# A change to a kernel

A Trainium2 kernel in raw Bass. Each change is traced through the code before it is run; then its result is given, and at the end why.

## The inputs

The reference program's inputs, by name, type and shape:

~~~text
L0_attn_x: float32 [8, 1024, 512]
L0_attn_W_in: float32 [512, 2048]
L0_attn_conv_w: float32 [1024, 1, 4]
L0_attn_conv_b: float32 [1024]
L0_attn_W_x: float32 [1024, 33]
L0_attn_A_log: float32 [1024, 16]
L0_attn_D_param: float32 [1024]
L0_attn_dt_bias: float32 [1024]
L0_attn_W_out: float32 [1024, 512]
L0_ffn_w_gate: float32 [1408, 512]
L0_ffn_w_up: float32 [1408, 512]
L0_ffn_w_down: float32 [512, 1408]
~~~

## The kernel

This version passes the check below. Parts that the changes do not touch are left out, as marked.

~~~python
from contextlib import ExitStack
import concourse.bass as bass
from concourse import mybir
F32 = mybir.dt.float32
F32R = mybir.dt.float32r
I32 = mybir.dt.int32
ALU = mybir.AluOpType
ACT = mybir.ActivationFunctionType
AX = mybir.AxisListType
P = 128
QB = 16
EXPONENT = 0x7F800000
# ... lines 13 to 15 left out
def ident_build(pool, ident, zeroed, ready):
    pool.memset(ident[:, :], 0.0).then_inc(zeroed, 1)
    pool.wait_ge(zeroed, 1)
    pool.affine_select(out=ident[:, :], in_=ident[:, :], compare_op=ALU.not_equal, fill=1.0,
                       base=0, pattern=[[-1, P]], channel_multiplier=1).then_inc(ready, 1)
class Step:
# ... lines 22 to 26 left out
    def plus(self, d):
        return Step(self.q + (self.p + d) // 4, (self.p + d) % 4) if (self.p + d) // 4 else Step(self.q, self.p + d)
    def exists(self, count):
        return not isinstance(self.q, int) or 0 <= 4 * self.q + self.p < count
    def named(self):
        return not isinstance(self.q, int) or self.q >= 0
    def at(self, per, off):
        return self.q * (4 * per) + (self.p * per + off)
    def of_parity(self):
        return self.q * 2 + (self.p // 2 + 1)
class Quant:
# ... lines 38 to 45 left out
    def scales(self, dve, src, width, n):
# ... lines 47 to 49 left out
        last = n.plus(-len(self.small))
        if last.named():
            dve.wait_ge(self.quantised, last.at(1, 1))
# ... lines 53 to 63 left out
    def scales_beside_round(self, dve, src, width, n, width_before, before):
# ... lines 65 to 71 left out
        last = n.plus(-len(self.small))
        if last.named():
            dve.wait_ge(self.quantised, last.at(1, 1))
# ... lines 75 to 102 left out
def phase_w(nc, ctx, w_gate, w_up, w_down, conv_w, gu, wd, ident, tap_d):
    H, I = w_gate.shape[1], w_gate.shape[0]
    NI, NH = I // P, H // P
    def sb(name, shape, dt=F32):
        return ctx.enter_context(nc.sbuf_tensor(name, shape, dt))
    def sem(name):
        return ctx.enter_context(nc.semaphore(name))
# ... lines 110 to 114 left out
    ND, KC = tap_d.shape[0], tap_d.shape[2]
    taps, diag = sb("w_taps", [P, ND, KC]), [sb(f"w_diag{p}", [P, KC, P]) for p in range(2)]
    turned = [ctx.enter_context(nc.psum_tensor(f"w_turned{p}", [P, 4, P], F32)) for p in range(4)]
# ... lines 118 to 127 left out
    groups = [(s, b, min(4, st[1] // P - b)) for s, st in enumerate(steps) for b in range(0, st[1] // P, 4)]
    last_group = {s: g for g, (s, _, _) in enumerate(groups)}
    block = ctx.enter_context(nc.Block())
    @block.sync
    def _(sp):
        for s, (src, width, _, _) in enumerate(steps):
# ... lines 134 to 139 left out
            if s >= 8 and s - 8 < ND:
# ... lines 141 to 143 left out
        for p in range(2):
            sp.wait_ge(diag_stored[p], 16 * (ND // 2))
    @block.gpsimd
    def _(pool):
        ident_build(nc.gpsimd, ident, zeroed, ident_ready)
# ... lines 149 to 164 left out
    def _(dve):
        g = 0
        for s in range(len(steps) + 2):
# ... lines 168 to 175 left out
            elif s == len(steps):
                quant.round(nc.vector, steps[s - 1][1], Step.number(s - 1))
            while g < len(groups) and groups[g][0] == s - 2:
# ... lines 179 to 183 left out
    def _(act):
        for g in range(len(groups)):
            src, (hi, _) = parts(g)
            act.wait_ge(w_turned, g + 1)
            nc.scalar.activation(hi, src, ACT.Copy).then_inc(w_hi, 1)
            if g < ND:
# ... lines 190 to 193 left out
                for k in range(KC):
                    nc.scalar.activation(diag[g % 2][:, k, :], ident[:, :], ACT.Copy,
                                         scale=taps[:, g, k:k + 1]).then_inc(diag_set, 1)
    @block.tensor
    def _(pe):
        pe.wait_ge(ident_ready, 1)
        for g, (s, b, nb) in enumerate(groups):
# ... lines 201 to 203 left out
            for k in range(nb):
                last = nc.tensor.transpose(turned[g % 4][:, k, :], wq[s % 2][:, (b + k) * P:(b + k + 1) * P],
                                           ident[:, :])
            last.then_inc(w_turned, 1)
def phase_a(nc, ctx, x, gu, wd, ident, res, xnt):
    T, H = x.shape
    I = gu[0].shape[2] // 2
    KH, NI = H // P, I // P
    TILES = T // P
    CH = xnt.shape[3] // P
    JS = [(a, min(a + 512, I)) for a in range(0, I, 512)]
    TG = [(a, min(a + 4, NI)) for a in range(0, NI, 4)]
    NJ, NT = len(JS), len(TG)
    def sb(name, shape, dt=F32):
        return ctx.enter_context(nc.sbuf_tensor(name, shape, dt))
    def psum(name, shape):
        return ctx.enter_context(nc.psum_tensor(name, shape, F32))
    def sem(name):
        return ctx.enter_context(nc.semaphore(name))
# ... lines 223 to 227 left out
    xntb = sb("xntb", [P, KH, P])
    xqt = [[sb(f"xqt{p}{s}", [P, KH, P], F32R) for s in range(2)] for p in range(2)]
# ... lines 230 to 233 left out
    rt = [sb(f"rt{p}", [P, H]) for p in range(2)]
    gate = [psum(f"gate{p}", [P, 512]) for p in range(2)]
    up = [psum(f"up{p}", [P, 512]) for p in range(2)]
    turn = [psum(f"turn{p}", [P, 4, P]) for p in range(2)]
    down = [psum(f"down{p}", [P, 512]) for p in range(2)]
# ... lines 239 to 261 left out
    def turn_bank(t, k):
        return (t.p * (NT + 2) + k) % 2
    assert (NT + 2) % 2 and NT == 3
    def rows(dram, t):
        start = t.at(P, 0)
        return dram[start:start + P, :] if isinstance(start, int) else dram[bass.ds(start, P), :]
    @block.sync
    def _(sp):
        def part(t):
            ahead, turned, done, due = t.plus(2), t.plus(1), t.plus(-3), t.plus(-1)
# ... lines 272 to 275 left out
            if done.exists(TILES):
                sp.wait_ge(res_ready, done.at(1, 1))
                sp.dma_start(rows(res, done), rt[done.p % 2][:, :]).then_inc(res_stored[done.p % 2], 16)
            if due.exists(TILES):
                if due.plus(-2).exists(TILES):
                    sp.wait_ge(res_stored[due.p % 2], due.plus(-2).of_parity() * 16)
                sp.dma_start(rt[due.p % 2][:, :], rows(x, due)).then_inc(rt_loaded[due.p % 2], 16)
            if turned.exists(TILES):
                sp.wait_ge(xnt_copied, turned.at(1, 1))
                c = turned.p * P
                dest = (xnt[turned.q, :, :, c:c + P] if isinstance(turned.q, int) else
# ... lines 287 to 293 left out
    def _(dve):
# ... lines 295 to 311 left out
        def multiply(t, j):
            a, b = JS[j]
            bank = gu_bank(t, j)
            if j == 0 and t.plus(-4).exists(TILES):
                dve.wait_ge(h_turned, t.plus(-4).at(NT, NT))
            dve.wait_ge(sg_ready, t.at(NJ, j + 1))
            nc.vector.tensor_tensor(h[t.p][:, a:b], up[bank][:, 0:b - a], sg[bank][:, 0:b - a],
                                    ALU.mult).then_inc(h_ready, 1)
        def low_h(t, g):
            a, b = TG[g]
            dve.wait_ge(hq_hi, t.plus(-2).at(NT, g + 1))
            nc.vector.tensor_tensor(hqt[1][:, a:b, :], turn[turn_bank(t, g)][:, 0:b - a, :],
                                    hqt[0][:, a:b, :].bitcast(F32), ALU.subtract).then_inc(hq_lo, 1)
        def low_x(t):
# ... lines 326 to 328 left out
            nc.vector.tensor_tensor(lo[:, :, :], turn[turn_bank(t, NT + 1)][:, :, :],
                                    hi[:, :, :].bitcast(F32), ALU.subtract).then_inc(xq_lo, 1)
        def part(t):
            after, before, done = t.plus(1), t.plus(-1), t.plus(-3)
            has_h = t.plus(-2).exists(TILES)
            if done.exists(TILES):
                dve.wait_ge(rt_loaded[done.p % 2], done.of_parity() * 16)
                dve.wait_ge(down_done, done.at(1, 1))
                nc.vector.tensor_tensor(rt[done.p % 2][:, :], down[done.p % 2][:, :], rt[done.p % 2][:, :],
# ... lines 338 to 379 left out
    def _(act):
        def silu(t, j):
            a, b = JS[j]
            bank = gu_bank(t, j)
# ... lines 384 to 386 left out
            nc.scalar.activation(sg[bank][:, 0:b - a], gate[bank][:, 0:b - a], ACT.Silu).then_inc(sg_ready, 1)
        def high_h(t, g):
# ... lines 389 to 391 left out
            act.wait_ge(h_turned, t.plus(-2).at(NT, g + 1))
            nc.scalar.activation(hqt[0][:, a:b, :], turn[turn_bank(t, g)][:, 0:b - a, :],
                                 ACT.Copy).then_inc(hq_hi, 1)
        def part(t):
# ... lines 396 to 406 left out
            if after.exists(TILES):
# ... lines 408 to 410 left out
                nc.scalar.activation(xntb[:, :, :], turn[turn_bank(t, NT)][:, :, :],
                                     ACT.Copy).then_inc(xnt_copied, 1)
            if t.exists(TILES):
                silu(t, 2)
            if after.exists(TILES):
                act.wait_ge(x_turned, after.at(2, 2))
                nc.scalar.activation(xqt[after.p % 2][0][:, :, :], turn[turn_bank(t, NT + 1)][:, :, :],
                                     ACT.Copy).then_inc(xq_hi, 1)
        over_tiles(act, part, 1, 2)
    @block.tensor
    def _(pe):
        def split_product(out, pairs):
            for k, ((left_hi, left_lo), (right_hi, right_lo)) in enumerate(pairs):
                nc.tensor.matmul(out, left_hi, right_hi, start=(k == 0), stop=False)
                nc.tensor.matmul(out, left_hi, right_lo, start=False, stop=False)
                last = nc.tensor.matmul(out, left_lo, right_hi, start=False, stop=(k == len(pairs) - 1))
            return last
        def turn_blocks(bank, src, a, b):
            for k in range(a, b):
                last = nc.tensor.transpose(bank[:, k - a, :], src[:, k * P:(k + 1) * P], ident[:, :])
            return last
        def gate_up(t, j):
            a, b = JS[j]
            bank = gu_bank(t, j)
# ... lines 435 to 438 left out
            for c, out in ((a, gate), (I + a, up)):
                last = split_product(out[bank][:, 0:b - a], [
                    ([xqt[t.p % 2][s][:, k, :] for s in range(2)],
                     [gu[s][:, k, c:c + b - a] for s in range(2)]) for k in range(KH)])
            last.then_inc(gu_done, 1)
        def turn_h(t, g):
# ... lines 445 to 447 left out
            if g == 2:
                pe.wait_ge(hq_lo, two.at(NT, 1))
            elif t.exists(TILES):
                pe.wait_ge((xnt_copied, xq_lo)[g], t.at(1, 1))
            else:
                pe.wait_ge(hq_lo, two.at(NT, g - 1))
            turn_blocks(turn[turn_bank(t, g)], h[two.p], *TG[g]).then_inc(h_turned, 1)
        def turn_x(t, k):
            after, two = t.plus(1), t.plus(-2)
            pe.wait_ge(*((ln_vec, after.at(4, 4)), (q_x.quantised, after.at(1, 1)))[k])
            if two.exists(TILES):
                pe.wait_ge(hq_lo, two.at(NT, 2 + k))
            elif t.exists(TILES):
                pe.wait_ge((xq_lo, xnt_copied)[k], t.at(1, 1))
            turn_blocks(turn[turn_bank(t, NT + k)], (xn, xq)[k], 0, KH).then_inc(x_turned, 1)
        def part(t):
# ... lines 464 to 479 left out
            if two.exists(TILES):
                if two.plus(-2).exists(TILES):
                    pe.wait_ge(res_ready, two.plus(-2).at(1, 1))
                pe.wait_ge(hq_lo, two.at(NT, NT))
# ... lines 484 to 487 left out
class Chunk:
# ... lines 489 to 496 left out
    def plus(self, d):
        return Chunk(self.q, self.r + d)
    def exists(self, count):
        return not isinstance(self.q, int) or 0 <= self.c < count
    def at(self, per, off):
        return self.q * (2 * per) + (self.r * per + off)
    def in_firsts(self, per, off):
        return self.q * per + (self.r // 2 * per + off)
def phase_b(nc, ctx, xnt, res, ssm_d, tap_d, ident, out, W_in, conv_w, conv_b, W_x, A_log, D_param, dt_bias, W_out):
    NC, KH, CL = xnt.shape[0], xnt.shape[2], xnt.shape[3]
    DI, NS = A_log.shape
    D = W_out.shape[1]
    ND, GD, NT, KC = DI // P, 4, CL // P, conv_w.shape[2]
    NR = 2 * NS + 1
    GW = GD * P
    SLOTS = 2 * NS
    LAG = 5
    assert ND == 2 * GD and NT == 4 and D == CL and GW == 512 and KC == 4
    def sb(name, shape, dt=F32):
        return ctx.enter_context(nc.sbuf_tensor(name, shape, dt))
    def psum(name, shape):
# ... lines 518 to 524 stand in the diff
    a_neg = sb("a_neg", [P, ND, NS])
    tap_diag = [sb(f"tap_diag{p}", [P, KC, P]) for p in range(2)]
    xb = [sb(f"xb{p}", [P, KC - 1 + CL]) for p in range(2)]
    xs = [sb(f"xs{p}", [P, CL]) for p in range(2)]
    x_in, x_z = sb("x_in", [P, KH, CL]), sb("x_z", [P, KH, CL])
    xc = sb("xc", [P, ND, CL])
    halo = sb("halo", [P, ND, KC - 1])
    dt = [sb(f"dt{g}", [P, GD, CL]) for g in range(2)]
    u = [sb(f"u{g}", [P, GD, CL]) for g in range(2)]
    acc = [sb(f"acc{g}", [P, NT, GW]) for g in range(2)]
    v = [sb(f"v{p}", [P, GD, CL]) for p in range(2)]
    h = [sb(f"hs{p}", [P, GD, CL]) for p in range(2)]
    b_rep = [sb(f"b_rep{p}", [P, CL]) for p in range(4)]
    dt_rep = sb("dt_rep", [P, CL])
    ssm_sb = sb("ssm_sb", [NR, CL])
    c_now, c_next = sb("c_now", [P, NT, NS]), sb("c_next", [P, NT, NS])
    carry = sb("carry", [P, NS, ND])
# ... lines 542 to 550 stand in the diff
    x_in_loaded, x_z_loaded = sem("x_in_loaded"), sem("x_z_loaded")
    ip_done, ip_copied, cv_done, cv_copied = sem("ip_done"), sem("ip_copied"), sem("cv_done"), sem("cv_copied")
    halo_kept, xc_ready, tap_loaded = sem("halo_kept"), sem("xc_ready"), [sem(f"tap_loaded{p}") for p in range(2)]
    ssm_done, ssm_copied, ssm_stored, dt_rep_loaded = (sem(s) for s in ("ssm_done", "ssm_copied", "ssm_stored", "dt_rep_loaded"))
    ct_done, ct_copied, c_set = sem("ct_done"), sem("ct_copied"), sem("c_set")
    sp_ops, relu_set, dt_ready, u_ready = sem("sp_ops"), sem("relu_set"), sem("dt_ready"), sem("u_ready")
    xs_ready, xd_done, acc_set = sem("xs_ready"), sem("xd_done"), sem("acc_set")
    z_done, z_copied, z_ready, y2_ready = sem("z_done"), sem("z_copied"), sem("z_ready"), sem("y2_ready")
    yt_done, yt_copied, wo_done, added = sem("yt_done"), sem("yt_copied"), sem("wo_done"), sem("added")
    rt_loaded, rt_stored = ([sem(f"{s}{p}") for p in range(2)] for s in ("rtb_loaded", "rtb_stored"))
    b_loaded = [sem(f"b_loaded{p}") for p in range(4)]
    v_ready, decay_ready, scanned, turned, summed, carried = (
        sem(s) for s in ("v_ready", "decay_ready", "scanned", "turned", "summed", "carried"))
    MM = [(0, "ip", 0), (4, "ip", 1), (7, "cv", 0), (10, "yt", 1, 0), (11, "ip", 2), (14, "cv", 1), (17, "yt", 1, 1),
          (17, "wo", 1, 0), (21, "ip", 3), (24, "cv", 2), (27, "wo", 1, 1), (30, "yt", 1, 2), (31, "cv", 3),
          (34, "xd", 1, 0), (35, "ip", 4), (38, "yt", 1, 3), (39, "wo", 1, 2), (42, "xd", 1, 1), (43, "ip", 5),
          (47, "wo", 1, 3), (50, "xd", 1, 2), (51, "xd", 1, 3), (52, "cv", 4), (54, "ip", 6), (58, "cv", 5),
          (60, "ip", 7), (64, "cv", 6), (66, "z", 0, 0), (70, "cv", 7), (72, "z", 0, 1), (76, "z", 0, 2),
          (79, "z", 0, 3), (83, "ssm"), (89, "yt", 0, 0), (90, "yt", 0, 1), (91, "wo", 0, 0), (95, "ct"),
          (95, "wo", 0, 1), (99, "yt", 0, 2), (100, "xd", 0, 0), (101, "wo", 0, 2), (104, "yt", 0, 3),
          (105, "xd", 0, 1), (106, "wo", 0, 3), (109, "xd", 0, 2), (111, "z", 1, 0), (114, "z", 1, 1),
          (118, "xd", 0, 3), (119, "z", 1, 2), (122, "z", 1, 3)]
    UNITS = {"ip": KH, "cv": KC, "z": KH, "wo": GD, "ssm": ND, "xd": 1, "yt": 1, "ct": 1}
    units_at = [[] for _ in range(4 * SLOTS)]
    place, room = 0, 1
    for i, part_ in enumerate(MM):
        for unit in range(UNITS[part_[1]]):
            while room == 0 or place < part_[0]:
                place += 1
# ... lines 580 to 586 stand in the diff
              13: [("yt", 1, 0), ("relu", 1, 1), ("exp", 1, 1)], 16: [("ip", 2), ("relu", 1, 2), ("relu", 1, 3)],
              19: [("cv", 1)], 20: [("yt", 1, 1)], 21: [("ln", 1, 0), ("ln", 1, 1)], 26: [("ip", 3)], 28: [("xs", 1, 0)],
              29: [("cv", 2)], 30: [("xs", 1, 1)], 33: [("yt", 1, 2)], 36: [("cv", 3)], 37: [("xd", 1, 0)],
              38: [("silu_xc", 0), ("silu_xc", 1), ("silu_xc", 2), ("silu_xc", 3)], 39: [("xs", 1, 2)],
              40: [("ip", 4)], 41: [("yt", 1, 3)], 42: [("xs", 1, 3)], 45: [("xd", 1, 1)],
              48: [("ip", 5)], 53: [("xd", 1, 2)], 54: [("xd", 1, 3)], 57: [("cv", 4)], 60: [("ip", 6)],
              63: [("cv", 5)], 66: [("ip", 7)], 69: [("cv", 6)], 72: [("z", 0, 0)], 75: [("cv", 7)],
              76: [("silu_xc", 4), ("silu_xc", 5), ("silu_xc", 6), ("silu_xc", 7)], 78: [("z", 0, 1)],
              81: [("z", 0, 2)], 87: [("z", 0, 3), ("silu_z", 0, 0), ("silu_z", 0, 1)], 92: [("ssm",), ("yt", 0, 0)],
              93: [("yt", 0, 1)], 96: [("xs", 0, 0)], 97: [("abs", 0, 0)],
              98: [("ct",), ("xs", 0, 1), ("abs", 0, 1)], 99: [("abs", 0, 2)], 100: [("abs", 0, 3)],
              102: [("yt", 0, 2), ("exp", 0, 0)], 103: [("xd", 0, 0), ("exp", 0, 1)], 105: [("xs", 0, 2)],
              107: [("yt", 0, 3), ("relu", 0, 0)], 108: [("xd", 0, 1)], 109: [("ln", 0, 0), ("ln", 0, 1)],
              110: [("xs", 0, 3)], 111: [("relu", 0, 1)], 112: [("xd", 0, 2)], 113: [("relu", 0, 2)],
              114: [("relu", 0, 3)], 116: [("z", 1, 0)], 120: [("z", 1, 1)], 121: [("xd", 0, 3)], 124: [("z", 1, 2)],
              127: [("z", 1, 3)]}
    DVE_AT = {21: [("add", 1, 0)], 29: [("add", 1, 1)], 42: [("add", 1, 2)], 50: [("add", 1, 3)],
              94: [("add", 0, 0)], 99: [("add", 0, 1)], 104: [("add", 0, 2)], 109: [("add", 0, 3)]}
    POOL_AT = {1: [("y2", 1, 0), ("y2", 1, 1)], 2: [("y2", 1, 2), ("y2", 1, 3)],
               6: [("sp", 1, 0), ("sp", 1, 1), ("du", 1, 0), ("du", 1, 1)], 8: [("sp", 1, 2), ("du", 1, 2)],
# ... lines 607 to 620 stand in the diff
        if what in ("abs", "exp", "ln", "relu", "sp", "du", "xs", "xd"):
            return c if g == 1 else c.plus(1)
        if what in ("wo", "yt", "y2", "silu_z", "add", "load", "store"):
            return c.plus(-1) if g == 1 else c
        return c
    def wait(eng, sem_, value):
        if not isinstance(value, int) or value > 0:
            eng.wait_ge(sem_, value)
    def over_chunks(eng, part):
        for r in (-1, 0, 1):
            part(Chunk(0, r))
        with eng.Fori(1, NC // 2 - 1) as q:
            part(Chunk(q, 0))
            part(Chunk(q, 1))
        for r in (0, 1, 2):
            part(Chunk(NC // 2 - 1, r))
    def copied_out(c, task):
        what, args = task[1], task[2:]
        o = whose(c, what, args[0] if args else None)
        if what == "ip":
            return o, ip_copied, o.at(ND, args[0] + 1)
        if what == "cv":
            return o, cv_copied, o.at(ND, args[0] + 1)
        if what in ("ssm", "ct"):
            return o, (ssm_copied if what == "ssm" else ct_copied), o.at(1, 1)
        return o, {"yt": yt_copied, "wo": added, "xd": acc_set, "z": z_copied}[what], o.at(8, 4 * args[0] + args[1] + 1)
    def token_rows(dram, c, t):
        start = c.at(CL, t * P)
        return dram[start:start + P, :] if isinstance(start, int) else dram[bass.ds(start, P), :]
    block = ctx.enter_context(nc.Block())
    @block.sync
    def _(sp):
        w_in_rows = W_in.rearrange("(k p) n -> p k n", p=P)
        for dest, src in ((tap_bias[:, :], conv_b.rearrange("(k p) -> p k", p=P)),
                          (dtb[:, :], dt_bias.rearrange("(k p) -> p k", p=P)),
                          (dpar[:, :], D_param.rearrange("(k p) -> p k", p=P)),
                          (a_neg[:, :, :], A_log.rearrange("(k p) n -> p k n", p=P)),
                          (w_x_raw[:, :, :], W_x.rearrange("(k p) n -> p k n", p=P))):
            sp.dma_start(dest, src, allow_slow_non_contiguous=True).then_inc(small_loaded, 16)
        sp.dma_start(w_in[:, :, 0:DI], w_in_rows[:, :, 0:DI]).then_inc(w_in_x_loaded, 16)
        def chunk_of(dram, c):
            return dram[c.c] if isinstance(c.q, int) else dram[bass.ds(c.c, 1)].rearrange("o p k t -> (o p) k t")
        def ssm_rows(c, a, b):
            return (ssm_d[c.c, a:b, :] if isinstance(c.q, int) else
                    ssm_d[bass.ds(c.c, 1), a:b, :].rearrange("o r t -> (o r) t"))
        def load_taps(o, i):
            wait(sp, cv_done, o.at(ND, i - 1))
            sp.dma_start(tap_diag[i % 2][:, :, :], tap_d[i]).then_inc(tap_loaded[i % 2], 16)
        sp.dma_start(x_in[:, :, :], chunk_of(xnt, Chunk(0, 0))).then_inc(x_in_loaded, 16)
# ... lines 670 to 676 stand in the diff
                wait(sp, ssm_stored, c.at(16, 16))
            row = NS + k % NS
            sp.dma_start(b_rep[k % 4][:, :], ssm_rows(c, row, row + 1).broadcast_to([P, CL])).then_inc(b_loaded[k % 4], 16)
        def move(c, what, *args):
            o = whose(c, what, *args[:1])
            if what == "tap":
                i, = args
# ... lines 684 to 689 stand in the diff
                    wait(sp, ip_done, o.at(ND, 0))
                    sp.dma_start(x_in[:, :, :], chunk_of(xnt, o)).then_inc(x_in_loaded, 16)
            elif what == "x_z":
                o = c.plus(1)
                if o.exists(NC):
                    wait(sp, z_done, o.at(8, 0))
                    sp.dma_start(x_z[:, :, :], chunk_of(xnt, o)).then_inc(x_z_loaded, 16)
            elif what == "ssm":
                if o.exists(NC):
                    wait(sp, u_ready, o.at(8, 0))
                    wait(sp, ssm_copied, o.at(1, 1))
                    sp.dma_start(ssm_rows(o, 0, NR), ssm_sb[:, :]).then_inc(ssm_stored, 16)
                    wait(sp, ssm_stored, o.at(16, 16))
                    sp.dma_start(dt_rep[:, :], ssm_rows(o, 2 * NS, NR).broadcast_to([P, CL])).then_inc(dt_rep_loaded, 16)
            elif o.exists(NC):
                g, t = args
                if what == "load":
                    wait(sp, rt_stored[t % 2], o.at(64, 32 * g + 16 * (t // 2)))
                    sp.dma_start(rt[t % 2][:, :], token_rows(res, o, t)).then_inc(rt_loaded[t % 2], 16)
                else:
                    wait(sp, added, o.at(8, 4 * g + t + 1))
                    sp.dma_start(token_rows(out if g else res, o, t), rt[t % 2][:, :]).then_inc(rt_stored[t % 2], 16)
        def part(c):
            for k in range(SLOTS):
                for what in SP_AT.get(k, ()):
                    move(c, *what)
                if k + 3 < SLOTS:
                    if c.exists(NC):
                        load_b(c, k + 3)
                elif c.plus(1).exists(NC):
                    load_b(c.plus(1), k + 3 - SLOTS)
        over_chunks(sp, part)
        for p in range(2):
            sp.wait_ge(rt_stored[p], 64 * NC)
    @block.gpsimd
    def _(pool):
        def drive(c, k):
            g = k // NS
            for j in range(GD):
                if j == 0:
                    wait(pool, b_loaded[k % 4], c.at(128, 16 * (k // 4) + 16))
                if k % NS == 0:
# ... lines 732 to 734 left out
        def extra(c, what, g, j):
            o = whose(c, what, g)
            if not o.exists(NC):
                return
            if what == "y2":
                wait(pool, z_ready, o.at(4, 2 * g + j // 2 + 1))
                wait(pool, summed, o.at(128, 64 * g + 61 + j))
                nc.gpsimd.tensor_tensor(sz[:, j, :], acc[g][:, j, :], sz[:, j, :], ALU.mult).then_inc(y2_ready, 1)
            elif what == "sp":
# ... lines 744 to 746 left out
            else:
                wait(pool, xc_ready, o.at(ND, GD * g + j + 1))
                wait(pool, dt_ready, o.at(8, 4 * g + j + 1))
                nc.gpsimd.tensor_tensor(u[g][:, j, :], dt[g][:, j, :], xc[:, GD * g + j, :], ALU.mult).then_inc(u_ready, 1)
        def part(c):
            for k in range(SLOTS):
                if c.exists(NC):
                    drive(c, k)
                for what in POOL_AT.get(k, ()):
                    extra(c, *what)
        over_chunks(pool, part)
    @block.scalar
    def _(act):
        act.wait_ge(small_loaded, 80)
        nc.scalar.activation(a_neg[:, :, :], a_neg[:, :, :], ACT.Exp).then_inc(a_exp, 1)
        def extra(c, what, *args):
            o = whose(c, what, *(args[:1] if what not in ("ip", "cv", "silu_xc") else ()))
            if not o.exists(NC):
# ... lines 765 to 771 stand in the diff
                    wait(act, halo_kept, o.in_firsts(ND, i + 1))
                    nc.scalar.activation(x[:, 0:KC - 1], halo[:, i, :], ACT.Copy)
                else:
                    nc.scalar.activation(halo[:, i, :], made[:, CL - KC + 1:CL], ACT.Copy).then_inc(halo_kept, 1)
                nc.scalar.activation(x[:, KC - 1:], made[:, :], ACT.Copy).then_inc(ip_copied, 1)
                return
            if what == "cv":
                i = args[0]
                if i % GD == 0:
                    g = i // GD
                    wait(act, u_ready, o.at(8, 4 * g - 4))
# ... lines 783 to 789 stand in the diff
                wait(act, cv_copied, o.at(ND, i + 1))
                nc.scalar.activation(xc[:, i, :], xc[:, i, :], ACT.Silu, bias=tap_bias[:, i:i + 1]).then_inc(xc_ready, 1)
                return
            if what in ("ssm", "ct"):
# ... lines 794 to 804 stand in the diff
            if what == "silu_z":
                two = sz[:, 2 * args[1]:2 * args[1] + 2, :]
                wait(act, z_copied, o.at(8, 4 * g + 2 * args[1] + 2))
                nc.scalar.activation(two, two, ACT.Silu).then_inc(z_ready, 1)
                return
            t = args[1]
# ... lines 811 to 817 stand in the diff
                wait(act, xd_done, o.at(ND, i - 1))
                nc.scalar.activation(xs[t % 2][:, :], xc[:, i, :], ACT.Copy, scale=dpar[:, i:i + 1]).then_inc(xs_ready, 1)
            elif what == "xd":
# ... lines 821 to 832 stand in the diff
                wait(act, dt_rep_loaded, o.at(16, 16))
                nc.scalar.activation(dt[g][:, t, :], dt_rep[:, :], ACT.Abs,
                                     bias=dtb[:, GD * g + t:GD * g + t + 1]).then_inc(sp_ops, 1)
            elif what == "relu":
                if t == 0:
                    wait(act, v_ready, o.at(128, 64 * g - 64))
                    wait(act, dt_rep_loaded, o.at(16, 16))
                nc.scalar.activation(u[g][:, t, :], dt_rep[:, :], ACT.Relu,
                                     bias=dtb[:, GD * g + t:GD * g + t + 1]).then_inc(relu_set, 1)
            else:
                two = dt[g][:, 2 * t:2 * t + 2, :]
                if what == "exp":
                    wait(act, sp_ops, o.at(16, 8 * g + 2 * t + 2))
                    nc.scalar.activation(two, two, ACT.Exp, scale=-1.0).then_inc(sp_ops, 1)
                else:
                    wait(act, sp_ops, o.at(16, 8 * g + 5 + t))
                    nc.scalar.activation(two, two, ACT.Ln, bias=1.0).then_inc(sp_ops, 1)
        def keep_states(c, k):
            g, s = k // NS, k % NS
            wait(act, scanned, c.at(128, 4 * k + 4))
            nc.scalar.activation(carry[:, s, GD * g:GD * g + GD], h[k % 2][:, :, CL - 1], ACT.Copy).then_inc(carried, 1)
        act.wait_ge(w_set, 1)
        def part(c):
            for n in range(4 * SLOTS):
                if c.exists(NC):
                    g, s, j = n // 64, n // 4 % NS, n % 4
# ... lines 859 to 861 left out
                    nc.scalar.activation(decay[n % 4][:, :], dt[g][:, j, :], ACT.Exp,
                                         scale=a_neg[:, GD * g + j, s:s + 1]).then_inc(decay_ready, 1)
                if n % 4 == 3:
                    kept, k = (c, n // 4 - 1) if n >= 4 else (c.plus(-1), SLOTS - 1)
                    if kept.exists(NC) and not kept.second:
                        keep_states(kept, k)
                for what in ACT_AT.get(n, ()):
                    extra(c, *what)
        over_chunks(act, part)
    @block.vector
    def _(dve):
        dve.wait_ge(small_loaded, 80)
        dve.wait_ge(a_exp, 1)
        nc.vector.tensor_scalar(a_neg[:, :, :], a_neg[:, :, :], -1.0, None, ALU.mult).then_inc(w_set, 1)
        for a, b in ((0, NS), (NS, 0), (2 * NS, 2 * NS)):
            n = NS if a < 2 * NS else 1
            nc.vector.tensor_copy(w_x[:, :, a:a + n], w_x_raw[:, :, b:b + n]).then_inc(w_set, 1)
        def extra(c, what, g, t):
            o = whose(c, what, g)
# ... lines 881 to 887 stand in the diff
            k = n // 4
            if j == 0:
                wait(dve, turned, c.at(128, 4 * (k - 2) + 4))
                if c.second and k < 2:
                    wait(dve, carried, c.in_firsts(32, 2 * NS - 1 + k))
                elif not c.second and k >= 2:
                    wait(dve, carried, c.in_firsts(32, k - 1))
            wait(dve, v_ready, c.at(128, n + 1))
            wait(dve, decay_ready, c.at(128, n + 1))
            nc.vector.tensor_tensor_scan(h[k % 2][:, j, :], decay[n % 4][:, :], v[k % 2][:, j, :],
                                         carry[:, s, GD * g + j:GD * g + j + 1] if c.second else 0.0,
                                         ALU.mult, ALU.add).then_inc(scanned, 1)
        def add_state(c, n):
            g, s, t = n // 64, n // 4 % NS, n % 4
            if s == 0:
                wait(dve, acc_set, c.at(8, 4 * g + 4))
                if g == 0 and t == 0:
                    wait(dve, c_set, c.at(1, 1))
# ... lines 906 to 912 stand in the diff
            for n in range(4 * SLOTS):
                before, m = (c, n - LAG) if n >= LAG else (c.plus(-1), n + 4 * SLOTS - LAG)
                if c.exists(NC):
                    scan(c, n)
                if before.exists(NC):
                    add_state(before, m)
                if n == LAG - 1 and c.exists(NC):
                    wait(dve, summed, c.at(128, 0))
                    wait(dve, ct_copied, c.at(1, 1))
                    nc.vector.tensor_copy(c_now[:, :, :], c_next[:, :, :]).then_inc(c_set, 1)
                for what in DVE_AT.get(n, ()):
                    extra(c, *what)
        over_chunks(dve, part)
    @block.tensor
    def _(pe):
        pe.wait_ge(w_in_x_loaded, 16)
        def products(c, n, unit):
            task = MM[n]
            what, args = task[1], task[2:]
            o = whose(c, what, *(args[:1] if what not in ("ip", "cv") else ()))
# ... lines 933 to 944 stand in the diff
                    wait(pe, x_in_loaded, o.at(16, 16))
                made, done = nc.tensor.matmul(bank[:, :], w_in[:, k, i * P:(i + 1) * P], x_in[:, k, :],
                                              start=first, stop=last), ip_done
            elif what == "cv":
                i, k = args[0], unit
                if first:
                    wait(pe, tap_loaded[i % 2], o.at(64, 16 * (i // 2) + 16))
                    wait(pe, ip_copied, o.at(ND, i + 1))
                tap = KC - 1 - k
                skip = 0 if o.second else k
                made, done = nc.tensor.matmul(bank[:, skip:], tap_diag[i % 2][:, tap, :], xb[i % 2][:, tap + skip:tap + CL],
                                              start=first, stop=last), cv_done
            elif what == "z":
                (g, t), k = args, unit
                if first:
                    if isinstance(c.q, int) and c.c == 0 and (g, t) == (0, 0):
                        pe.wait_ge(w_in_z_loaded, 16)
                    wait(pe, x_z_loaded, o.at(16, 16))
                made, done = nc.tensor.matmul(bank[:, :], x_z[:, k, t * P:(t + 1) * P],
                                              w_in[:, k, DI + g * GW:DI + (g + 1) * GW],
                                              start=first, stop=last), z_done
            elif what == "ssm":
                if first and isinstance(c.q, int) and c.c == -1:
                    pe.wait_ge(w_set, 4)
                wait(pe, xc_ready, o.at(ND, unit + 1))
                made, done = nc.tensor.matmul(bank[0:NR, :], w_x[:, unit, :], xc[:, unit, :],
                                              start=first, stop=last), ssm_done
            elif what == "ct":
                wait(pe, ssm_copied, o.at(1, 1))
                for t in range(NT):
                    made, done = nc.tensor.matmul(bank[:, t * NS:(t + 1) * NS], ssm_sb[0:NS, t * P:(t + 1) * P],
                                                  ident[0:NS, 0:NS], start=True, stop=True), ct_done
            elif what == "xd":
                g, j = args
                wait(pe, xs_ready, o.at(ND, GD * g + j + 1))
                for t in range(NT):
                    made, done = nc.tensor.transpose(bank[:, t * P:(t + 1) * P], xs[j % 2][:, t * P:(t + 1) * P],
                                                     ident[:, :]), xd_done
            elif what == "yt":
                g, t = args
                wait(pe, y2_ready, o.at(8, 4 * g + t + 1))
                for j in range(GD):
                    made, done = nc.tensor.transpose(bank[:, j * P:(j + 1) * P], sz[:, t, j * P:(j + 1) * P],
                                                     ident[:, :]), yt_done
# ... lines 989 to 1007 stand in the diff
                before, m = (c, n - 4) if n >= 4 else (c.plus(-1), n + 4 * SLOTS - 4)
                if before.exists(NC):
                    turn_states(before, m)
                for i, unit in units_at[n]:
                    products(c, i, unit)
        over_chunks(pe, part)
def program(nc, x, W_in, conv_w, conv_b, W_x, A_log, D_param, dt_bias, W_out, w_gate, w_up, w_down, out):
    T, H = x.shape
    I = w_gate.shape[0]
    CL = 512
    res = nc.dram_tensor("res_d", [T, H], F32, kind="Internal").ap()
    xnt = nc.dram_tensor("xnt_d", [T // CL, P, H // P, CL], F32, kind="Internal").ap()
    ssm = nc.dram_tensor("ssm_d", [T // CL, 2 * A_log.shape[1] + 1, CL], F32, kind="Internal").ap()
    tap = nc.dram_tensor("tap_d", [conv_w.shape[0] // P, P, conv_w.shape[2], P], F32, kind="Internal").ap()
    with ExitStack() as whole:
        ident = whole.enter_context(nc.sbuf_tensor("ident", [P, P], F32))
        with ExitStack() as ffn:
            gu = [ffn.enter_context(nc.sbuf_tensor(f"gu{s}", [P, H // P, 2 * I], F32R)) for s in range(2)]
            wd = [ffn.enter_context(nc.sbuf_tensor(f"wd{s}", [P, I // P, H], F32R)) for s in range(2)]
            with ExitStack() as ctx:
                phase_w(nc, ctx, w_gate, w_up, w_down, conv_w, gu, wd, ident, tap)
            with ExitStack() as ctx:
                phase_a(nc, ctx, x, gu, wd, ident, res, xnt)
        with ExitStack() as ctx:
            phase_b(nc, ctx, xnt, res, ssm, tap, ident, out, W_in, conv_w, conv_b, W_x, A_log, D_param, dt_bias, W_out)
_INS = ['L0_attn_x', 'L0_attn_W_in', 'L0_attn_conv_w', 'L0_attn_conv_b', 'L0_attn_W_x', 'L0_attn_A_log',
        'L0_attn_D_param', 'L0_attn_dt_bias', 'L0_attn_W_out', 'L0_ffn_w_gate', 'L0_ffn_w_up', 'L0_ffn_w_down']
def kernel(**inputs):
# ... lines 1036 to 1039 left out
    arrays, args = {}, []
    for name in _INS:
        a = np.ascontiguousarray(inputs[name])
        arrays[f"in_{name}"] = a
        args.append(nc.dram_tensor(f"in_{name}", a.shape, mybir.dt.from_np(a.dtype), kind="ExternalInput").ap())
    shape = inputs['L0_attn_x'].shape
    out = nc.dram_tensor("out_0", shape, F32, kind="ExternalOutput").ap()
    args[0] = args[0].rearrange("b l d -> (b l) d")
    program(nc, *args, out.rearrange("b l d -> (b l) d"))
    r = run_bass_kernel_spmd(nc, [arrays], core_ids=[0])
    return r.results[0]["out_0"]
~~~

## The check

Each version is built for the chip and then run in the instruction-level simulator with its race detector on. The run must end, and the outputs must be finite and agree with the reference within bounds. A version can fail by a data race, a semaphore race, a deadlock, NaN or inf, wrong values, a read of memory that it has not written, or a refusal by the build. The simulator fills memory that was never written with NaN and refuses most reads of bytes that still belong to an earlier tile.

## Change 1, to the kernel above

~~~diff
--- before.py
+++ after.py
@@ -518,7 +518,7 @@
         return ctx.enter_context(nc.psum_tensor(name, shape, F32))
     def sem(name):
         return ctx.enter_context(nc.semaphore(name))
-    w_in, w_out = sb("w_in", [P, KH, 2 * DI]), sb("w_out", [P, ND, D])
+    w_in, w_out = sb("w_in", [P, KH, 2 * DI]), sb("w_out", [P, GD, D])
     w_x_raw = sb("w_x_raw", [P, ND, NR])
     w_x = sb("w_x", [P, ND, NR])
     tap_bias, dtb, dpar = sb("tap_bias", [P, ND]), sb("dtb", [P, ND]), sb("dpar", [P, ND])
@@ -542,9 +542,10 @@
     sz = sb("sz", [P, NT, GW])
     yt = [sb(f"yt{p}", [P, GD, P]) for p in range(2)]
     rt = [sb(f"rtb{p}", [P, D]) for p in range(2)]
-    decay = [psum(f"decay{p}", [P, CL]) for p in range(4)]
-    ht = [psum(f"ht{p}", [P, GD, P]) for p in range(2)]
+    decay = [sb(f"decay{p}", [P, CL]) for p in range(4)]
+    ht = [psum(f"ht{p}", [P, GD, P]) for p in range(4)]
     mm = [psum(f"mm{p}", [P, 512]) for p in range(2)]
+    tt = [psum(f"tt{p}", [P, 512]) for p in range(2)]
     small_loaded, w_in_x_loaded, w_in_z_loaded, w_out_loaded = (
         sem(s) for s in ("small_loaded", "w_in_x_loaded", "w_in_z_loaded", "w_out_loaded"))
     a_exp, w_set = sem("a_exp"), sem("w_set")
@@ -580,7 +581,9 @@
                 room = (4 * (place + 1)) // 3 - (4 * place) // 3
             units_at[place].append((i, unit))
             room -= 1
-    assert len(MM) % 2 == 0 and room >= 0
+    turns = [m[1] in ("xd", "yt") for m in MM]
+    place_of = {m[1:]: sum(turns[n] == turns[i] for i in range(n)) for n, m in enumerate(MM)}
+    assert sum(turns) % 2 == 0 and len(MM) % 2 == 0 and room >= 0
     ACT_AT = {4: [("silu_z", 1, 0), ("silu_z", 1, 1)],
               6: [("ip", 0), ("abs", 1, 0)], 7: [("abs", 1, 1)], 8: [("abs", 1, 2)], 9: [("ip", 1), ("abs", 1, 3)],
               10: [("exp", 1, 0)], 12: [("cv", 0), ("relu", 1, 0)],
@@ -607,14 +610,20 @@
                9: [("sp", 1, 3), ("du", 1, 3)], 22: [("y2", 0, 0), ("y2", 0, 1)], 23: [("y2", 0, 2), ("y2", 0, 3)],
                29: [("sp", 0, 0), ("du", 0, 0)], 30: [("sp", 0, 1), ("du", 0, 1)],
                31: [("sp", 0, 2), ("sp", 0, 3), ("du", 0, 2), ("du", 0, 3)]}
-    SP_AT = {2: [("load", 1, 0), ("load", 1, 1)], 5: [("tap", 2)], 7: [("tap", 3)], 8: [("store", 1, 0)],
+    SP_AT = {2: [("w_out", 1), ("load", 1, 0), ("load", 1, 1)], 5: [("tap", 2)], 7: [("tap", 3)], 8: [("store", 1, 0)],
              9: [("store", 1, 1), ("load", 1, 2)], 10: [("tap", 4), ("load", 1, 3)], 11: [("tap", 5)], 13: [("store", 1, 2)],
-             15: [("store", 1, 3)], 16: [("tap", 6)], 17: [("tap", 7), ("x_in",)], 19: [("tap", 0)],
+             15: [("store", 1, 3), ("w_out", 0)], 16: [("tap", 6)], 17: [("tap", 7), ("x_in",)], 19: [("tap", 0)],
              20: [("load", 0, 0), ("load", 0, 1)], 21: [("tap", 1)], 23: [("ssm",)], 25: [("store", 0, 0)],
              26: [("store", 0, 1), ("load", 0, 2)], 27: [("load", 0, 3)], 28: [("store", 0, 2)], 29: [("store", 0, 3)],
              31: [("x_z",)]}
     def bank_of(*task):
-        return next(n for n, m in enumerate(MM) if m[1:] == task) % 2
+        return (tt if task[0] in ("xd", "yt") else mm)[place_of[task] % 2]
+    def two_before(c, n):
+        same, left = turns[n], 2
+        while left:
+            n, c = (n - 1, c) if n else (len(MM) - 1, c.plus(-1))
+            left -= turns[n] == same
+        return c, MM[n]
     def whose(c, what, g=None):
         if what in ("ip", "cv", "ssm", "ct", "silu_xc"):
             return c.plus(1)
@@ -670,7 +679,7 @@
         for i in range(2):
             load_taps(Chunk(0, 0), i)
         sp.dma_start(w_in[:, :, DI:2 * DI], w_in_rows[:, :, DI:2 * DI]).then_inc(w_in_z_loaded, 16)
-        sp.dma_start(w_out[:, :, :], W_out.rearrange("(k p) n -> p k n", p=P)).then_inc(w_out_loaded, 16)
+        w_out_rows = W_out.rearrange("(k p) n -> p k n", p=P)
         def load_b(c, k):
             wait(sp, v_ready, c.at(128, 4 * (k - 4) + 4))
             if k % 4 == 0 or k < 3:
@@ -684,6 +693,12 @@
                 o = c.plus(1 if i >= 2 else 2)
                 if o.exists(NC):
                     load_taps(o, i)
+            elif what == "w_out":
+                g, = args
+                o = c.plus(-g)
+                if o.exists(NC):
+                    wait(sp, wo_done, o.at(8, 4 * g))
+                    sp.dma_start(w_out[:, :, :], w_out_rows[:, GD * g:GD * g + GD, :]).then_inc(w_out_loaded, 16)
             elif what == "x_in":
                 o = c.plus(2)
                 if o.exists(NC):
@@ -765,7 +780,7 @@
                 return
             if what == "ip":
                 i = args[0]
-                x, made = xb[i % 2], mm[bank_of("ip", i)]
+                x, made = xb[i % 2], bank_of("ip", i)
                 wait(act, cv_done, o.at(ND, i - 1))
                 wait(act, ip_done, o.at(ND, i + 1))
                 if o.second:
@@ -783,7 +798,7 @@
                     wait(act, xs_ready, o.at(8, 4 * g - 4))
                     wait(act, ssm_done, o.at(1, 0))
                 wait(act, cv_done, o.at(ND, i + 1))
-                nc.scalar.activation(xc[:, i, :], mm[bank_of("cv", i)][:, :], ACT.Copy).then_inc(cv_copied, 1)
+                nc.scalar.activation(xc[:, i, :], bank_of("cv", i)[:, :], ACT.Copy).then_inc(cv_copied, 1)
                 return
             if what == "silu_xc":
                 i = args[0]
@@ -794,11 +809,11 @@
                 if what == "ssm":
                     wait(act, ssm_stored, o.at(16, 0))
                     wait(act, ssm_done, o.at(1, 1))
-                    nc.scalar.activation(ssm_sb[:, :], mm[bank_of("ssm")][0:NR, :], ACT.Copy).then_inc(ssm_copied, 1)
+                    nc.scalar.activation(ssm_sb[:, :], bank_of("ssm")[0:NR, :], ACT.Copy).then_inc(ssm_copied, 1)
                 else:
                     wait(act, c_set, o.at(1, 0))
                     wait(act, ct_done, o.at(1, 1))
-                    nc.scalar.activation(c_next[:, :, :], mm[bank_of("ct")][:, 0:NT * NS].rearrange("p (t s) -> p t s", t=NT),
+                    nc.scalar.activation(c_next[:, :, :], bank_of("ct")[:, 0:NT * NS].rearrange("p (t s) -> p t s", t=NT),
                                          ACT.Copy).then_inc(ct_copied, 1)
                 return
             g = args[0]
@@ -811,7 +826,7 @@
             if what == "z":
                 wait(act, yt_done, o.at(8, 4 * g))
                 wait(act, z_done, o.at(8, 4 * g + t + 1))
-                nc.scalar.activation(sz[:, t, :], mm[bank_of("z", g, t)][:, :], ACT.Copy).then_inc(z_copied, 1)
+                nc.scalar.activation(sz[:, t, :], bank_of("z", g, t)[:, :], ACT.Copy).then_inc(z_copied, 1)
             elif what == "xs":
                 i = GD * g + t
                 wait(act, xc_ready, o.at(ND, i + 1))
@@ -821,12 +836,12 @@
                 wait(act, y2_ready, o.at(8, 4 * g - 4))
                 wait(act, xd_done, o.at(8, 4 * g + t + 1))
                 nc.scalar.activation(acc[g][:, :, t * P:(t + 1) * P],
-                                     mm[bank_of("xd", g, t)][:, :].rearrange("p (t d) -> p t d", t=NT),
+                                     bank_of("xd", g, t)[:, :].rearrange("p (t d) -> p t d", t=NT),
                                      ACT.Copy).then_inc(acc_set, 1)
             elif what == "yt":
                 wait(act, wo_done, o.at(8, 4 * g + t - 1))
                 wait(act, yt_done, o.at(8, 4 * g + t + 1))
-                nc.scalar.activation(yt[t % 2][:, :, :], mm[bank_of("yt", g, t)][:, :].rearrange("p (j d) -> p j d", j=GD),
+                nc.scalar.activation(yt[t % 2][:, :, :], bank_of("yt", g, t)[:, :].rearrange("p (j d) -> p j d", j=GD),
                                      ACT.Copy).then_inc(yt_copied, 1)
             elif what == "abs":
                 wait(act, decay_ready, o.at(128, 64 * g - 64))
@@ -881,7 +896,7 @@
             if o.exists(NC):
                 wait(dve, rt_loaded[t % 2], o.at(64, 32 * g + 16 * (t // 2) + 16))
                 wait(dve, wo_done, o.at(8, 4 * g + t + 1))
-                nc.vector.tensor_tensor(rt[t % 2][:, :], mm[bank_of("wo", g, t)][:, :], rt[t % 2][:, :],
+                nc.vector.tensor_tensor(rt[t % 2][:, :], bank_of("wo", g, t)[:, :], rt[t % 2][:, :],
                                         ALU.add).then_inc(added, 1)
         def scan(c, n):
             g, s, j = n // 64, n // 4 % NS, n % 4
@@ -906,7 +921,7 @@
             else:
                 wait(dve, summed, c.at(128, n - 3))
             wait(dve, turned, c.at(128, n + 1))
-            nc.vector.scalar_tensor_tensor(out=acc[g][:, t, :], in0=ht[n % 2][:, :, :].rearrange("p j d -> p (j d)"),
+            nc.vector.scalar_tensor_tensor(out=acc[g][:, t, :], in0=ht[n % 4][:, :, :].rearrange("p j d -> p (j d)"),
                                            scalar=c_now[:, t, s:s + 1], in1=acc[g][:, t, :],
                                            op0=ALU.mult, op1=ALU.add).then_inc(summed, 1)
         def part(c):
@@ -933,12 +948,11 @@
             if not o.exists(NC):
                 return
             if unit == 0:
-                for back in range(n - 2, -len(MM) - 1, -2):
-                    owner, sem_, value = copied_out(c if back >= 0 else c.plus(-1), MM[back % len(MM)])
-                    if owner.exists(NC):
-                        wait(pe, sem_, value)
-                        break
-            bank, first, last = mm[n % 2], unit == 0, unit == UNITS[what] - 1
+                earlier, had = two_before(c, n)
+                owner, sem_, value = copied_out(earlier, had)
+                if owner.exists(NC):
+                    wait(pe, sem_, value)
+            bank, first, last = bank_of(*task[1:]), unit == 0, unit == UNITS[what] - 1
             if what == "ip":
                 i, k = args[0], unit
                 if first:
@@ -989,19 +1003,18 @@
             else:
                 (g, t), j = args, unit
                 if first:
-                    if isinstance(c.q, int) and c.c == 0 and (g, t) == (0, 0):
-                        pe.wait_ge(w_out_loaded, 16)
+                    wait(pe, w_out_loaded, o.at(32, 16 * g + 16))
                     wait(pe, yt_copied, o.at(8, 4 * g + t + 1))
-                made, done = nc.tensor.matmul(bank[:, :], yt[t % 2][:, j, :], w_out[:, GD * g + j, :],
+                made, done = nc.tensor.matmul(bank[:, :], yt[t % 2][:, j, :], w_out[:, j, :],
                                               start=first, stop=last), wo_done
             if last:
                 made.then_inc(done, 1)
         def turn_states(c, n):
             k, t = n // 4, n % 4
             wait(pe, scanned, c.at(128, 4 * k + 4))
-            wait(pe, summed, c.at(128, n - 1))
+            wait(pe, summed, c.at(128, n - 3))
             for j in range(GD):
-                last = nc.tensor.transpose(ht[n % 2][:, j, :], h[k % 2][:, j, t * P:(t + 1) * P], ident[:, :])
+                last = nc.tensor.transpose(ht[n % 4][:, j, :], h[k % 2][:, j, t * P:(t + 1) * P], ident[:, :])
             last.then_inc(turned, 1)
         def part(c):
             for n in range(4 * SLOTS):
~~~

### Trace

1. The hunks, in order.
 - `w_out` shrinks from `[P, ND, D]` to `[P, GD, D]`.
 - `decay[4]` moves from PSUM to SBUF; `ht` grows from 2 to 4 banks; `tt[2]` is new in PSUM.
 - `turns`, `place_of` and an assertion are added.
 - `SP_AT` gains `("w_out", 1)` at slot 2 and `("w_out", 0)` at slot 15.
 - `bank_of` now returns a tensor; `two_before` is new.
 - The single `w_out` load becomes a `move` task that waits on `wo_done`.
 - The ACT and DVE readers take `bank_of(...)` directly.
 - `add_state` and `turn_states` use `ht[n % 4]`, and the PE wait becomes `n - 3`.
 - PE `products`: the backward search for an existing owner becomes one `two_before` lookup.
 - `wo` waits on `w_out_loaded` at `o.at(32, 16 * g + 16)` and indexes `w_out[:, j, :]`.

2. Space. PSUM before: 4 + 2 + 2 = 8 banks. After: `ht` 4, `mm` 2, `tt` 2 = 8, each tile 512 fp32 = 2 KiB. SBUF per partition: `w_out` falls from 8·512·4 = 16384 to 8192 bytes, and `decay` adds 4·2048 = 8192. The net is 0, so space closes.

3. `decay` in SBUF. ACT writes it and DVE reads it in `tensor_tensor_scan` after `decay_ready`. Both engines may access SBUF. The tile index `n % 4` is unchanged, so the reuse distance is unchanged. Start partitions are all 0.

4. `ht` with four banks. PE writes `ht[n % 4]` after `summed >= 128c + n - 3`. That count means `add_state` n-4 is finished, and n-4 is the previous user of the bank. DVE reads after `turned >= n + 1`. This closes.

5. `w_out` reload. For chunk 0, slot 15 loads half 0 with `wo_done >= 0`, and `w_out_loaded` becomes 16. PE `wo 0 0` waits for 16. At c=1, slot 2 has o=0 and waits `wo_done >= 4`; the load brings 32, and `wo 1 0` waits for 32. At c=1, slot 15 waits `wo_done >= 8`; `wo 1 3` belongs to place 47 and is not held by anything from slot 15 of SP. Two loads are never in flight together, because each `wo_done` count needs the `wo` products that waited for the earlier load. No semaphore race and no cycle appears here.

6. Places. MM has 50 entries, of which 16 are `xd` or `yt` and 34 are others, so both parities carry across chunks. The others in order are: ip0 0, ip1 1, cv0 2, ip2 3, cv1 4, wo10 5, ip3 6, cv2 7, wo11 8, cv3 9, ip4 10, wo12 11, ip5 12, wo13 13, cv4 14, ip6 15, cv5 16, ip7 17, cv6 18, z00 19, cv7 20, z01 21, z02 22, z03 23, ssm 24, wo00 25, ct 26, wo01 to wo03 27 to 29, z10 to z13 30 to 33. The keys are unique, and `bank_of("ssm")` finds `("ssm",)`.

7. Middle chunk. All owners exist, so each first unit waits for the copy of the product two places earlier in its own pool, which is the bank's previous user. At n=0 the walk wraps with `c.plus(-1)`. This closes.

8. Edge chunk c = -1. Here `z` has owner -1 and `wo` has owner -1 or -2; neither exists. `ip`, `cv`, `ssm`, `ct` have owner 0 and run. The removed loop went on backwards until an owner existed; the new code waits for nothing when `two_before` names a missing one. Does each such product find another wait?
 - cv2 (7): `two_before` is wo10, missing. The bank's last real user is ip2 (3). The wait `ip_copied >= 3` for cv2's own input covers it.
 - ip4 (10): wo11 is missing; the last user is ip3 (6). PE already waited `ip_copied >= 4` for cv3.
 - ip6 (15): wo13 is missing, and so is wo12; the last user is cv3 (9). PE waited `ip_copied >= 5` for cv4. ACT copies ip4 at slot 40, after `silu_xc` 3 at slot 38, which waits `cv_copied >= 4`. Covered.

9. ssm (24) at c = -1. The walk from n=32 meets z03 (n=31), then z02 (n=30), and returns `(c, z02)`. Its owner is chunk -1, `exists` is false, and there is no wait. The bank is `mm[24 % 2]` = `mm[0]`. The last real user of `mm[0]` is cv7, place 20 (n=28 less 8 turns). Its reader is ACT at slot 75: `nc.scalar.activation(xc[:, i, :], bank_of("cv", i)[:, :], ACT.Copy)`, after `cv_done >= 8`.

10. What else could hold ssm unit 0 until that copy is finished? Its waits are `pe.wait_ge(w_set, 4)`, set early by DVE, and `wait(pe, xc_ready, o.at(ND, unit + 1))`, which is `xc_ready >= 1`. `silu_xc` 0 to 3 run at ACT slot 38, before ip4 is copied at slot 40, so `xc_ready` is already at 4 when PE comes to cv7. Only unit 4 asks for `xc_ready >= 5`, which lies behind the cv7 copy. Between cv7 and ssm on PE stand z01, z02 and z03, which return at once; `turn_states` does not run, since its chunk is -1 or lower.

11. So PE issues the last cv7 matmul and then ssm units 0 to 3 with `start=True` into `bank[0:NR, :]` of `mm[0]`, while ACT may only begin reading that bank once cv7 has raised `cv_done`. Nothing orders the ACT read before the PE write. The Trainium skill's PSUM page says that a TensorE write and a ScalarE read on one bank and quadrant together raise `PSUM_COLLISION`, and the bytes overlap as well. In the simulator the unordered accesses come first.

12. Remaining places. ct (26) has `two_before` ssm, which exists. ip0 of the next chunk (`mm[0]`, last user ct) finds z12 missing, but xd01 earlier on PE waits `xs_ready >= 2`, and ACT issues xs01 after the ct copy at slot 98. In `tt`, xd03 follows xd01. At c=0, xd10 (place 3) finds yt11 missing; its wait on `xs_ready >= 5` refers to an ACT instruction issued after the xd03 copy. These are weaker, in ACT queue order, and none is met earlier.

13. Weighing. Space, the `w_out` halves, and `ht` hold. The lost search past missing owners leaves ssm at c = -1 unguarded against the ACT copy of cv7 in `mm[0]`. The gap is there on every schedule and is met in the first pass over the chunks. The forecast is a data race on a PSUM bank.

Verdict before the run: it fails with a data race (chance of passing: 4 in 100).

### Result

The version failed with a data race.

~~~text
PsumBankConflict: PSUM bank conflict (core 0): Activation READ(mm0) and the earlier PE WRITE(mm0) both use PSUM bank 4, partitions 0-31, and nothing orders them: the earlier instruction is PE instruction #8136 and engine Activation is only synchronized with PE instructions through #8132.
Prior Instruction I-18251 :  PE Matmult wait:S[xc_ready]>=4 out=[dt.float32@mm0_set:[[512, 33], [1, 512]]] in=[dt.float32@xc_set+1536:[[4096, 128], [1, 512]], dt.float32@w_x_set+99:[[264, 128], [1, 33]]] start_tensor_calc=False stop_tensor_calc=False tile_size=(128, 64) tile_position=(0, 0) 
Current Instruction I-8669 : ACT Activation wait:S[cv_done]>=8 out=[dt.float32@xc_set+3584:[[4096, 128], [1, 512]]] in=[dt.float32@mm0_set:[[512, 128], [1, 512]], 0, 1, 0] func=ActivationFunctionType.Copy  update:S[cv_copied]++1
~~~

## Trying a fix

Steps 9 to 11 found it: PE #8136, waiting `xc_ready>=4`, is ssm unit 3 in `mm0`; ACT's cv7 copy, waiting `cv_done>=8`, is synchronized only through #8132. The repair must continue each search to that bank's last existing owner, covering step 12's places too.

~~~diff
--- before.py
+++ after.py
@@ -624,5 +624,5 @@
             n, c = (n - 1, c) if n else (len(MM) - 1, c.plus(-1))
             left -= turns[n] == same
-        return c, MM[n]
+        return c, n
     def whose(c, what, g=None):
         if what in ("ip", "cv", "ssm", "ct", "silu_xc"):
@@ -949,8 +949,11 @@
                 return
             if unit == 0:
-                earlier, had = two_before(c, n)
-                owner, sem_, value = copied_out(earlier, had)
-                if owner.exists(NC):
-                    wait(pe, sem_, value)
+                earlier, had = c, n
+                for _ in range(turns.count(turns[n]) // 2):
+                    earlier, had = two_before(earlier, had)
+                    owner, sem_, value = copied_out(earlier, MM[had])
+                    if owner.exists(NC):
+                        wait(pe, sem_, value)
+                        break
             bank, first, last = bank_of(*task[1:]), unit == 0, unit == UNITS[what] - 1
             if what == "ip":
~~~

At c = -1, ssm now passes z02 and z00 or other missing owners until cv6 or cv7, whichever used `mm[0]` last, and waits for its copy. Pool sizes 34 and 16 keep parity over the wrap; 17 and 8 steps cover one full round. Each wait names an earlier PE product whose ACT or DVE copy does not need the waiting one, so no cycle appears. Space is unchanged. The remaining risk is a fault in the `w_out` reload or `ht` hidden until now. Chance of passing: 90 in 100.

The patched version passed the check.

The run confirms the resumed search and meets no deadlock or hidden fault; the patched version was not run on a chip. The patch cures the fault, keeps both pools, and only waits for the bank's last existing owner. The forecast's "z00 or other missing owners until cv6 or cv7" is false: `z` 0 0 is place 19 and uses `mm[1]`; from 24 the search skips place 22 and stops at `cv` 7, place 20.

## Why change 1 failed

The deciding rule comes from the code: a missing owner never used the bank, so the wait must go to the last product that did, unless another wait already orders that product's reader first. Before the change, `for back in range(n - 2, -len(MM) - 1, -2)` searched on until an owner existed. On a chip, a TensorE write and a ScalarE read that meet in one bank and quadrant collide and can return wrong data, as the Trainium skill's PSUM page states.

The trace in hindsight. Steps 9 and 10 decided it. Step 11 is false in "ssm units 0 to 3 with `start=True`": the code has `start=first`, so unit 0 alone starts the group. Step 12 left out the tail. At c = NC, `wo` 1 2 (place 11) found `cv` 3 missing and got no wait for the `added` of `wo` 1 0 in `mm[1]`. That is a likely second race, which no run showed; in the patched version the search passes `cv` 3 and `cv` 2 and reaches `wo` 1 0.

To carry over. When a bank-reuse wait that searches back to the last existing owner becomes a fixed look-back, list the skipped products in the first and last chunks of the pipeline. For each, find another wait that orders the true last reader of the bank before the new write.
